# A change to a kernel

A Trainium2 kernel in raw Bass. Each change is traced through the code before it is run; then its result is given, and at the end why.

## The inputs

From the reference program:

~~~python
kernel_name = 'mk_sandwich_d4_jaxref_r8_ea86f2'
~~~

The reference program's inputs, by name, type and shape:

~~~text
L0_attn_x: float32 [8, 512, 128]
L0_attn_wq_w: float32 [128, 128]
L0_attn_wq_b: float32 [128]
L0_attn_wk_w: float32 [128, 128]
L0_attn_wk_b: float32 [128]
L0_attn_wv_w: float32 [128, 128]
L0_attn_wv_b: float32 [128]
L0_attn_wo_w: float32 [128, 128]
L0_attn_wo_b: float32 [128]
L0_attn_qn_w: float32 [8]
L0_attn_kn_w: float32 [8]
L0_ffn_w1_w: float32 [512, 128]
L0_ffn_w1_s: float32 [512]
L0_ffn_w2_w: float32 [512, 128]
L0_ffn_w2_s: float32 [512]
L0_ffn_h1_w: float32 [512, 512]
L0_ffn_h1_s: float32 [512]
L0_ffn_h2_w: float32 [512, 512]
L0_ffn_h2_s: float32 [512]
L0_ffn_w3_w: float32 [128, 512]
L0_ffn_w3_s: float32 [128]
L1_attn_W_qkv: float32 [384, 128]
L1_attn_b_qkv: float32 [384]
L1_ffn_norm_scale: float32 [128]
L1_ffn_gate_w: float32 [32, 128]
L1_ffn_gate_b: float32 [32]
L1_ffn_w1: float32 [32, 256, 128]
L1_ffn_b1: float32 [32, 256]
L1_ffn_w2: float32 [32, 128, 128]
L1_ffn_b2: float32 [32, 128]
L2_attn_norm_in_w: float32 [128]
L2_attn_conv_w: float32 [128, 1, 4]
L2_attn_conv_b: float32 [128]
L2_attn_q_w: float32 [128, 1024]
L2_attn_k_w: float32 [128, 1024]
L2_attn_v_w: float32 [128, 1024]
L2_attn_out_w: float32 [1024, 128]
L2_attn_alpha_w: float32 [128, 1024]
L2_attn_alpha_b: float32 [1024]
L2_attn_beta_w: float32 [128, 16]
L2_attn_beta_b: float32 [16]
L2_attn_head_norm_w: float32 [16, 64]
L2_attn_u1_w: float32 [128, 64]
L2_attn_u1_b: float32 [64]
L2_attn_u2_w: float32 [64, 128]
L2_attn_u2_b: float32 [128]
L2_attn_ff_norm_w: float32 [128]
L2_attn_ff_w1: float32 [128, 512]
L2_attn_ff_w3: float32 [128, 512]
L2_attn_ff_w2: float32 [512, 128]
L2_ffn_ln_w: float32 [128]
L2_ffn_Wg: float32 [128, 8]
L2_ffn_bg: float32 [8]
L2_ffn_W1a: float32 [8, 128, 512]
L2_ffn_b1a: float32 [8, 512]
L2_ffn_W1b: float32 [8, 128, 512]
L2_ffn_b1b: float32 [8, 512]
L2_ffn_W2: float32 [8, 512, 128]
L2_ffn_b2: float32 [8, 128]
L3_attn_Wq: float32 [128, 128]
L3_attn_bq: float32 [128]
L3_attn_Wdown: float32 [128, 32]
L3_attn_bdown: float32 [32]
L3_attn_Wup: float32 [32, 256]
L3_attn_bup: float32 [256]
L3_attn_Wout: float32 [128, 128]
L3_attn_bout: float32 [128]
L3_ffn_Wg: float32 [128, 8]
L3_ffn_gamma: float32 [8, 128]
L3_ffn_beta: float32 [8, 128]
L3_ffn_W1: float32 [8, 128, 512]
L3_ffn_b1: float32 [8, 512]
L3_ffn_W2: float32 [8, 512, 128]
L3_ffn_b2: float32 [8, 128]
~~~

## The kernel

This version passes the check below. Parts that the changes do not touch are left out, as marked.

~~~python
from contextlib import ExitStack
import numpy as np
import concourse.bass as bass
from concourse import mybir
F32 = mybir.dt.float32
I32 = mybir.dt.int32
ALU = mybir.AluOpType
ACT = mybir.ActivationFunctionType
AX = mybir.AxisListType
STAGES = (0, 1, 2, 3, 4, 5, 6, 7)
B, L, D = 8, 512, 128
P = 128
# ... lines 13 to 22 left out
    def link(self, ins):
        ins.then_inc(self.sem, 1)
        self.n += 1
        self.eng.wait_ge(self.sem, self.n)
class Core:
    def __init__(self, nc, ctx, A):
# ... lines 29 to 39 left out
        self.psum = ctx.enter_context(nc.psum_tensor("psum", [P, 8, L], F32))
        self.ps = [self.psum[:, i, :] for i in range(8)]
# ... lines 42 to 49 left out
class Stage:
# ... lines 51 to 54 left out
        core.stage_ctx, core.stage_tag, core.tokens = self.ctx, tag, {}
    def sb(self, name, shape, dt=F32):
        return self.ctx.enter_context(self.c.nc.sbuf_tensor(f"{self.tag}_{name}", shape, dt))
# ... lines 58 to 204 left out
HC = HID // P
# ... lines 206 to 363 left out
def stage_moe(core, tag, E, topk, inner, eps, residual, kind):
# ... lines 365 to 404 left out
    n_ready = [s(f"normed{i}_ready") for i in range(2)]
    logits_ready, ex_ready, ex_done = s("logits_ready"), s("ex_ready"), s("ex_done")
    comb_ready, combT_ps, combT_ready = s("combine_ready"), s("combineT_ps"), s("combineT_ready")
    cb_ready, r_free, consts_ready = s("combine_b2_ready"), s("router_bank_free"), s("consts_ready")
    bank_r = c.ps[6]
    with nc.Block() as block:
# ... lines 411 to 423 left out
        def _(pe):
# ... lines 425 to 447 left out
            def up(u, xb):
# ... lines 449 to 451 left out
                if relu:
                    if u % FC == 0:
                        pe.wait_ge(n_ready[e % 2], 1)
                        pe.sem_clear(n_ready[e % 2])
# ... lines 456 to 465 left out
            def down(u):
# ... lines 467 to 472 left out
                for t in range(TB):
                    r = pe.matmul(c.ps[4 + e % 2][:, t * P:(t + 1) * P], h[:, u % 2, t * P:(t + 1) * P],
                                  wd[u // UQ][:, u % UQ, :], start=(m == 0 and t == 0), stop=(m == FC - 1),
                                  skip_group_check=True)
# ... lines 477 to 517 left out
        def _(a):
# ... lines 519 to 535 left out
            a.wait_ge(consts_ready, 1)
            a.sem_clear(consts_ready)
# ... lines 538 to 579 left out
        def _(v):
# ... lines 581 to 614 left out
            def make_normed(e, b):
                if e < E:
                    v.tensor_scalar(nrm[:, e % 2, :], c.xT[:, bass.ds(b * L, L)], eg[:, e:e + 1], eb[:, e:e + 1],
                                    ALU.mult, ALU.add).then_inc(n_ready[e % 2], 1)
# ... lines 619 to 635 left out
            v.sem_inc(consts_ready, 1)
# ... lines 637 to 700 left out
H, HD = 16, 8
# ... lines 702 to 707 left out
def stage_attn0(core):
# ... lines 709 to 745 left out
    def half(h):
        return slice(h * (P // 2), (h + 1) * (P // 2))
    def out_cols(t):
        return (6, t * (H // 2) * PW) if t < 3 else (7, 0)
    with nc.Block() as block:
# ... lines 751 to 768 left out
        def _(pe):
# ... lines 770 to 783 left out
            def project_v():
                for j in range(NB):
                    for h in range(2):
                        r = pe.matmul(c.psum[half(h), 2 + j // 8, (j % 8) * 64:(j % 8 + 1) * 64], xTp[:, j * QB:j * QB + KW],
# ... lines 788 to 790 left out
            def scores(t):
                pe.wait_ge(s_free, 1)
                pe.sem_clear(s_free)
                for n in range(P // QB):
                    j = t * (P // QB) + n
                    for h in range(2):
                        r = pe.matmul(c.psum[n * QB:(n + 1) * QB, h, :], qT[half(h), j * QB:(j + 1) * QB],
                                      kz[half(h), :, j * QB:j * QB + KW], start=True, stop=True)
# ... lines 799 to 806 left out
            def values(t):
# ... lines 808 to 810 left out
                for i in range(H // 2):
                    for n in range(P // QB):
                        r = pe.matmul(c.psum[n * QB:(n + 1) * QB, bank, at + i * PW:at + (i + 1) * PW],
# ... lines 814 to 862 left out
        def _(a):
# ... lines 864 to 891 left out
            def probs_turned():
                a.wait_ge(pt_ps, 1)
                a.sem_clear(pt_ps)
                a.activation(pT[:].rearrange("p i q -> p (i q)"), c.psum[:, 4:6, :].rearrange("p a n -> p (a n)"),
# ... lines 896 to 902 left out
            with a.Fori(0, B) as b:
                a.wait_ge(v_ps, 1)
                a.sem_clear(v_ps)
                for h in range(2):
                    r = a.activation(vz[half(h), :, :, h * (HD + 1):h * (HD + 1) + HD],
                                     c.psum[half(h), 2:4, :].rearrange("p a (j i d) -> p (a j) i d", i=H // 2, d=HD), ACT.Copy)
# ... lines 909 to 925 left out
        def _(v):
# ... lines 927 to 932 left out
            for h in range(2):
                v.memset(vz[half(h), :, :, h * (HD + 1) + HD:(h + 1) * (HD + 1)], 1.0)
# ... lines 935 to 940 left out
            def unscaled():
                v.wait_ge(qk_ps, 1)
                v.sem_clear(qk_ps)
                ch.link(v.tensor_tensor(raw[:].rearrange("p (t h) d -> p t (h d)", t=TB),
                                        c.psum[:, 2:4, :].rearrange("p a (t n) -> p (a t) n", t=2),
# ... lines 946 to 960 left out
            def masked(t):
                v.wait_ge(s_ready, 1)
                v.sem_clear(s_ready)
                ch.link(v.tensor_tensor(pr[:, t, :, :], c.psum[:, 0:2, :].rearrange("p a (h k) -> p (a h) k", k=KW),
# ... lines 965 to 1004 left out
def stage_attn1(core):
# ... lines 1006 to 1025 left out
    o_ready, y_free = s("out_ready"), s("out_free")
# ... lines 1027 to 1158 left out
def stage_attn3(core):
# ... lines 1160 to 1192 left out
    with nc.Block() as block:
# ... lines 1194 to 1312 left out
        def _(v):
# ... lines 1314 to 1321 left out
            def rotate():
# ... lines 1323 to 1328 left out
                kv = c.psum[:, 1:3, :].rearrange("p a (t n) -> p (a t) n", t=2)
# ... lines 1330 to 1333 left out
                half = HD // 2
                for t in range(TB):
# ... lines 1336 to 1339 left out
                    v.tensor_tensor(x2[:, :, 0:half], x[:, :, half:HD],
                                    sin[:, t, 0:half].unsqueeze(1).broadcast_to((P, 2 * H, half)), ALU.mult)
                    r = v.tensor_tensor(x2[:, :, half:HD], x[:, :, 0:half],
                                        sin[:, t, half:HD].unsqueeze(1).broadcast_to((P, 2 * H, half)), ALU.mult)
# ... lines 1344 to 1389 left out
CH = 64
NC = L // CH
LEVELS = 6
# ... lines 1393 to 1396 left out
WCOLS = 5 * P + 2
def stage_delta_in(core):
# ... lines 1399 to 1406 left out
    hs = st.sb("hs", [P, L])
    bt = st.sb("bt", [P, NC, NPAIR])
# ... lines 1409 to 1411 left out
    with nc.Block() as block:
# ... lines 1413 to 1422 left out
        def _(pe):
# ... lines 1424 to 1426 left out
            with pe.Fori(0, B) as b:
# ... lines 1428 to 1439 left out
                for u in range(NC):
                    for h in range(2):
                        r = pe.matmul(c.psum[h * DH:(h + 1) * DH, 6, u * NPAIR:(u + 1) * NPAIR], hs[:, u * CH:(u + 1) * CH],
# ... lines 1443 to 1450 left out
        def _(a):
# ... lines 1452 to 1454 left out
            with a.Fori(0, B) as b:
# ... lines 1456 to 1462 left out
                a.wait_ge(hs_free, 1)
                a.sem_clear(hs_free)
                a.activation(c.xT[:, bass.ds(b * L, L)], cv[:, 1, :], ACT.Silu, bias=cb[:])
                a.activation(hs[:], cv[:, 1, :], ACT.Silu, bias=cb[:]).then_inc(hs_ready, 1)
                a.wait_ge(b_ready, 1)
                a.sem_clear(b_ready)
                ch.link(a.activation(c.beta[:, :, bass.ds(b * TB, TB), :],
                                     bt[:].rearrange("p (t h) a -> p a t h", h=2), ACT.Sigmoid))
                a.sem_inc(b_done, 1)
            a.wait_ge(hs_free, 1)
            a.sem_clear(hs_free)
        @block.vector
        def _(v):
            ch = Chain(v, core.lasting_sem("dve_chain"))
            ch.reset()
            st.wait_loads(v)
            ch.link(v.memset(hp[:], 0.0))
            v.sem_inc(bank_free, 1)
            with v.Fori(0, B) as b:
                ch.reset()
                pre.dve(v, ch, b)
                v.wait_ge(hp_ready, 1)
                v.sem_clear(hp_ready)
                ch.link(v.tensor_scalar(cv[:, 0, :], hp[:, 0:L], cw[:, 0:1], None, ALU.mult))
                for k in range(1, KCONV):
                    r = v.scalar_tensor_tensor(cv[:, k % 2, :], hp[:, k:k + L], cw[:, k:k + 1],
                                               cv[:, (k + 1) % 2, :], ALU.mult, ALU.add)
                    ch.link(r)
                v.sem_inc(cv_ready, 1)
                v.wait_ge(b_ps, 1)
                v.sem_clear(b_ps)
                ch.link(v.tensor_tensor(bt[:], c.ps[6][:, 0:NC * NPAIR].rearrange("p (u a) -> p u a", u=NC),
                                        bb[:].unsqueeze(1).broadcast_to((P, NC, NPAIR)), ALU.add))
                v.sem_inc(bank_free, 1)
                v.sem_inc(b_ready, 1)
                v.wait_ge(b_done, 1)
                v.sem_clear(b_done)
            v.wait_ge(pre.y_free, 1)
            v.sem_clear(pre.y_free)
            v.memset(c.xn[:], 0.0)
    st.ctx.close()
def stage_delta(core):
    st = Stage(core, "e")
    c, nc, s = core, core.nc, core.sem
    load = st.load
    HC = CH // 2
    low = load("low", [P, LEVELS, HC])
    lowi = st.sb("lowi", [P, LEVELS, HC], I32)
    eye = load("eye", [P, CH])
    eyei = st.sb("eyei", [P, CH], I32)
    ow = load("ow", [P, NPAIR, D])
    hnw = load("hnw", [P, NPAIR])
    ones, hm = st.sb("ones", [P, DH]), st.sb("headmask", [P, 2])
    half_power = st.sb("half_power", [P, 16])
    W, hs = st.sb("w", [P, WCOLS]), st.sb("hs", [P, L])
    sq, kn, kqn, kdn = st.sb("sq", [P, 2, L]), st.sb("kn", [P, L]), st.sb("kqn", [P, 2, L]), st.sb("kdn", [P, 2, L])
    al, be, tail, tailn = st.sb("al", [P, L]), st.sb("be", [P, L]), st.sb("tail", [P, L]), st.sb("tailn", [P, L])
    k, kd, kdH, tH = st.sb("k", [P, L]), st.sb("kd", [P, 2, L]), st.sb("kdH", [P, 2, L]), st.sb("tH", [P, TB])
    N = st.sb("N", [P, LEVELS - 1, L])
    T, TT0, TT, TTH = (st.sb(n, [P, L]) for n in ("T", "TT0", "TT", "TTH"))
    Z, ZX, TX, NA = st.sb("Z", [P, NC, HC]), st.sb("ZX", [P, TB, CH]), st.sb("TX", [P, TB, CH]), st.sb("NA", [P, TB, CH])
    AT, ATX = st.sb("AT", [P, L]), st.sb("ATX", [P, TB, 4, CH])
    ket, bvn, bv = st.sb("ket", [P, NC, DH]), st.sb("bvn", [P, NC, DH]), st.sb("bv", [P, NC, DH])
    owp = st.sb("owp", [P, D])
    S, U = st.sb("S", [P, DH]), st.sb("U", [P, 2, DH])
    y, ysq = st.sb("y", [P, L]), st.sb("ysq", [P, L])
    ssb, rk = st.sb("ssb", [P, 2, TB, 2]), st.sb("rk", [P, TB, 2])
    rq = [st.sb(f"rq{n}", [P, 2 * TB]) for n in range(3)]
    su = st.sb("su", [P, TB, 2])
    w_ready, w_free, hs_ready, hs_free = s("w_ready"), s("w_free"), s("hs_ready"), s("hs_free")
    qk_ps, sq_ready, ss_ps, ss_ready, root_ready = s("qk_ps"), s("sq_ready"), s("ss_ps"), s("ss_ready"), s("root_ready")
    rk_ready, rk_ps, ab_ps, al_ready, be_ready = s("rk_ready"), s("rk_ps"), s("ab_ps"), s("alpha_ready"), s("beta_ready")
    kq_ready, kq_pe, kd_ready = s("kq_ready"), s("kq_to_pe"), s("kd_ready")
    v_ps, bv_read, bv_moved = s("v_ps"), s("v_read"), s("bv_moved")
    k_free, kd_free, even_ready, kn_free = s("k_free"), s("kd_free"), s("even_ready"), s("kn_free")
    d_ps, at_free, gr0_ps, gr_ps, gr_fwd, gr_free = s("diag_ps"), s("AT_free"), s("gram0_ps"), s("gram_ps"), s("gram_seen"), s("gram_free")
    n_ready, lv_ready, z_ps, z_ready = s("N_ready"), s("scaled_ready"), s("Z_ps"), s("Z_ready")
    t_ps, t_copied, t_ready, tt_ready = s("T_ps"), s("T_copied"), s("T_ready"), s("TT_ready")
    l5_act, gx_fwd, nx_ready = s("kd5_to_act"), s("cross_seen"), s("cross_ready")
    zx_ps, zx_ready, tx_ps, tx_ready = s("ZX_ps"), s("ZX_ready"), s("TX_ps"), s("TX_ready")
# ... lines 1543 to 1549 stand in the diff
    def half(h):
        return slice(h * DH, (h + 1) * DH)
    def chunk(u):
        return slice(u * CH, (u + 1) * CH)
    def block(t):
        return slice(t * P, (t + 1) * P)
    def odd(ap, m):
        return ap.rearrange("p (b c) -> p b c", c=2 * m)[:, :, m:2 * m]
    def even(ap, m):
        return ap.rearrange("p (b c) -> p b c", c=2 * m)[:, :, 0:m]
    def tails(l, of=tail):
        if l == 0:
            return al[:]
        at = L - (L >> (l - 1))
        return of[:, at:at + (L >> l)]
    def both_odd(ap, m):
        return ap.rearrange("p n (b c) -> p n b c", c=2 * m)[:, :, :, m:2 * m]
    def both_even(ap, m):
        return ap.rearrange("p n (b c) -> p n b c", c=2 * m)[:, :, :, 0:m]
    chunks = lambda ap: ap.rearrange("p (u n) -> p u n", u=NC)
    eyes = eye[:].unsqueeze(1).broadcast_to((P, NC, CH))
    with nc.Block() as block_:
        @block_.sync
        def _(sp):
            st.issue_loads(sp)
            sp.dma_start(W[:], c.A["e_w"][0:P, :]).then_inc(w_ready, 16)
            with sp.Fori(0, LAST + 1) as i:
                sp.wait_ge(w_free, 1)
                sp.sem_clear(w_free)
                sp.dma_start(W[:], c.A["e_w"][bass.ds((((i + 1) % LAST) // B) * P, P), :]).then_inc(w_ready, 16)
            sp.wait_ge(w_free, 1)
            sp.sem_clear(w_free)
        @block_.gpsimd
        def _(g):
            ch = Chain(g, core.lasting_sem("pool_chain"))
            ch.reset()
            def carry_k(l, src):
                m, nb = 1 << l, L >> (l + 1)
                gate = tails(l).rearrange("p (b o) -> p b o", o=2)[:, :, 1:2].broadcast_to((P, nb, m))
                return g.tensor_tensor(even(k[:], m), even(src[:], m), gate, ALU.mult)
            def carry_kq(l, dst, src):
                m, nb = 1 << l, L >> (l + 1)
                gate = tails(l).rearrange("p (b o) -> p b o", o=2)[:, :, 0:1]
                return g.tensor_tensor(both_odd(dst[:], m), both_odd(src[:], m),
                                       gate.unsqueeze(1).broadcast_to((P, 2, nb, m)), ALU.mult)
            def tail_products():
                for l in range(LEVELS + 1):
                    pairs = tails(l, tailn).rearrange("p (b o) -> p b o", o=2)
                    ch.link(g.tensor_tensor(tails(l + 1, tailn), pairs[:, :, 0], pairs[:, :, 1], ALU.mult))
            def hidden(i):
                g.tensor_copy(hs[:], c.xT[:, bass.ds((i % B) * L, L)]).then_inc(hs_ready, 1)
            def roots():
                g.wait_ge(ss_ready, 1)
                g.sem_clear(ss_ready)
                flat_ss = ssb[:].rearrange("p n t h -> p (n t h)")
                g.tensor_tensor(flat_ss, flat_ss, half_power[:], ALU.pow).then_inc(root_ready, 1)
            def gated_queries():
                g.wait_ge(al_ready, 1)
                g.sem_clear(al_ready)
                return g.tensor_tensor(kdn[:, 1, :], kqn[:, 1, :], al[:], ALU.mult)
            def gated_keys():
                g.wait_ge(kq_ready, 1)
                g.sem_clear(kq_ready)
                return g.tensor_tensor(kdn[:, 0, :], kqn[:, 0, :], al[:], ALU.mult)
            def carry(l):
                g.wait_ge(gr_ps, 1)
                g.sem_clear(gr_ps)
                g.sem_inc(gr_fwd, 1)
                r = carry_kq(l, kd, kd)
                if l + 1 == LEVELS:
                    r.then_inc(l5_act, 1)
                carry_k(l, k).then_inc(lv_ready, 1)
            g.memset(half_power[:], 0.5)
            for t in (AT, T, TTH, k, tailn):
                g.memset(t[:], 0.0)
            for t in (NA, ket, bv, ATX, kdH):
                g.memset(t[:], 0.0)
            g.memset(tH[:], 0.0)
            ch.link(g.memset(N[:], 0.0))
            g.sem_inc(kdh_done, 1)
            g.sem_inc(rs_ready, 1)
            hidden(0)
            roots()
            gated_queries()
            ch.link(gated_keys())
            g.sem_inc(kd_ready, 1)
            g.sem_inc(kd_free, 1)
            tail_products()
            with g.Fori(0, LAST + 1) as i:
                ch.reset()
                g.wait_ge(k_free, 1)
                g.sem_clear(k_free)
                carry_k(0, kn)
                carry_kq(0, kd, kdn).then_inc(lv_ready, 1)
                ch.link(g.tensor_copy(tail[:], tailn[:]))
                carry(1)
                g.sem_inc(kn_free, 1)
                g.wait_ge(hs_free, 1)
                g.sem_clear(hs_free)
                hidden(i + 1)
                g.tensor_copy(owp[:], ow[:, bass.ds(((i + LAST - 1) % LAST) // B, 1), :].rearrange("p o d -> p (o d)"))
                carry(2)
                carry(3)
                roots()
                carry(4)
                gated_queries()
                tail_products()
                carry(5)
                gated_keys().then_inc(kd_ready, 1)
                g.wait_ge(su_ready, 1)
                g.sem_clear(su_ready)
                flat_su = su[:].rearrange("p t h -> p (t h)")
                g.tensor_tensor(flat_su, flat_su, c.mhalf[:, 0:2 * TB], ALU.pow).then_inc(rs_ready, 1)
                g.wait_ge(gr_ps, 1)
                g.sem_clear(gr_ps)
                g.sem_inc(gx_fwd, 1)
                carry_k(LEVELS, k).then_inc(ks_done, 1)
                carry_kq(LEVELS, kdH, kd).then_inc(kdh_done, 1)
                g.tensor_copy(tH[:], tails(LEVELS + 1)).then_inc(kd_free, 1)
            g.wait_ge(hs_free, 1)
            g.sem_clear(hs_free)
        @block_.tensor
        def _(pe):
            st.wait_loads(pe)
            pe.wait_ge(consts_ready, 1)
            pe.sem_clear(consts_ready)
            def diagonal():
                pe.wait_ge(ket_ready, 1)
                pe.sem_clear(ket_ready)
                for u in range(NC):
                    for h in range(2):
                        r = pe.matmul(c.psum[half(h), X_, chunk(u)], kn[half(h), chunk(u)], kqn[half(h), 1, chunk(u)],
                                      start=True, stop=True)
                r.then_inc(d_ps, 1)
            def gram(l, keys, gated, done):
                m = 1 << l
                free = gr_free if l else nx_ready
                pe.wait_ge(free, 1)
                pe.sem_clear(free)
                for u in range(NC):
                    for h in range(2):
                        r = pe.matmul(c.psum[half(h), G_, chunk(u)], keys[half(h), chunk(u)],
                                      both_odd(gated[half(h), :, chunk(u)], m), start=True, stop=True)
                r.then_inc(done, 1)
            def scaled_gram(l):
                pe.wait_ge(lv_ready, 1)
                pe.sem_clear(lv_ready)
                gram(l, k, kd, gr_ps)
            def cross_gram():
                pe.wait_ge(lv_ready, 1)
                pe.sem_clear(lv_ready)
                pe.wait_ge(gr_free, 1)
                pe.sem_clear(gr_free)
                for t in range(TB):
                    for h in range(2):
# ... lines 1705 to 1718 stand in the diff
                pe.wait_ge(t_ready, 1)
                pe.sem_clear(t_ready)
                for u in range(NC):
                    for h in range(2):
                        r = pe.matmul(c.psum[half(h), Z_, u * HC:(u + 1) * HC], N[half(h), l - 1, chunk(u)],
                                      even(T[half(h), chunk(u)], 1 << l), start=True, stop=True)
                r.then_inc(z_ps, 1)
            def t_step(l):
                pe.wait_ge(z_ready, 1)
                pe.sem_clear(z_ready)
                if l > 1:
                    pe.wait_ge(tt_ready, 1)
                    pe.sem_clear(tt_ready)
                left = (TT0, TT, TT, TT, TTH)[l - 1]
                for u in range(NC):
                    for h in range(2):
                        r = pe.matmul(even(c.psum[half(h), T_, chunk(u)], 1 << l), left[half(h), chunk(u)], Z[half(h), u, :],
                                      start=False, stop=False, skip_group_check=True)
                r.then_inc(t_ps, 1)
            def cross_z():
                pe.wait_ge(t_ready, 1)
                pe.sem_clear(t_ready)
                for t in range(TB):
                    for h in range(2):
                        r = pe.matmul(c.psum[half(h), Z_, chunk(t)], NA[half(h), t, :], T[half(h), chunk(2 * t)], start=True, stop=True)
                r.then_inc(zx_ps, 1)
            def cross_t():
                pe.wait_ge(zx_ready, 1)
                pe.sem_clear(zx_ready)
                pe.wait_ge(tt_ready, 1)
                pe.sem_clear(tt_ready)
                for t in range(TB):
                    for h in range(2):
                        r = pe.matmul(c.psum[half(h), Z_, chunk(TB + t)], ZX[half(h), t, :], TTH[half(h), chunk(2 * t + 1)],
                                      start=True, stop=True)
                r.then_inc(tx_ps, 1)
            def solve(t):
                if t == 0:
                    pe.wait_ge(tx_ready, 1)
                    pe.sem_clear(tx_ready)
                else:
                    pe.wait_ge(r_ready, 1)
                    pe.sem_clear(r_ready)
                for h in range(2):
                    pe.matmul(c.psum[half(h), H_, P:P + DH], TTH[half(h), chunk(2 * t)], bv[half(h), 2 * t, :], start=True, stop=True)
                for h in range(2):
                    pe.matmul(c.psum[half(h), H_, P + DH:2 * P], TX[half(h), t, :], bv[half(h), 2 * t, :], start=True, stop=False)
                for h in range(2):
                    r = pe.matmul(c.psum[half(h), H_, P + DH:2 * P], TTH[half(h), chunk(2 * t + 1)], bv[half(h), 2 * t + 1, :],
                                  start=False, stop=True)
                r.then_inc(u_ps, 1)
            def state_and_output(t):
                pe.wait_ge(u_ready, 1)
                pe.sem_clear(u_ready)
                if t + 1 < TB:
                    for n in range(2):
                        for h in range(2):
                            r = pe.matmul(c.psum[half(h), H_, 2 * P:2 * P + DH], ket[half(h), 2 * t + n, :], U[half(h), n, :],
                                          start=(n == 0), stop=(n == 1))
                    r.then_inc(s_ps, 1)
                for h in range(2):
                    pe.matmul(c.psum[half(h), O_, block(t)], U[half(h), 0, :], ATX[half(h), t, 0:2, :],
                              start=(t == 0), stop=False, skip_group_check=True)
                for h in range(2):
                    r = pe.matmul(c.psum[half(h), O_, chunk(2 * t + 1)], U[half(h), 1, :], ATX[half(h), t, 2, :],
                                  start=False, stop=True, skip_group_check=True)
                if t + 1 == TB:
                    r.then_inc(o_ps, 1)
            def from_state(t):
                if t == 1:
                    pe.wait_ge(kdh_done, 1)
                    pe.sem_clear(kdh_done)
                pe.wait_ge(s_ready, 1)
                pe.sem_clear(s_ready)
                for n in range(2):
                    for h in range(2):
                        r = pe.matmul(c.psum[half(h), H_, chunk(n)], kdH[half(h), 0, chunk(2 * t + n)], S[half(h), :],
                                      start=True, stop=True)
                r.then_inc(p_ps, 1)
                for h in range(2):
                    pe.matmul(c.psum[half(h), O_, block(t)], S[half(h), :], kdH[half(h), 1, block(t)],
                              start=True, stop=False, skip_group_check=True)
            def project_qk():
                pe.wait_ge(w_ready, 16)
                pe.sem_clear(w_ready)
                pe.wait_ge(hs_ready, 1)
                pe.sem_clear(hs_ready)
                for n in range(2):
                    r = pe.matmul(c.ps[Q_ + n][:], W[:, n * P:(n + 1) * P], hs[:], start=True, stop=True)
                r.then_inc(qk_ps, 1)
            def square_sums():
                pe.wait_ge(sq_ready, 1)
                pe.sem_clear(sq_ready)
                for n in range(2):
                    for t in range(TB):
                        at = 2 * (n * TB + t)
                        r = pe.matmul(c.ps[X_][:, at:at + 2], sq[:, n, block(t)], hm[:], start=True, stop=True)
                r.then_inc(ss_ps, 1)
            def project_gates():
                for n in range(2):
                    r = pe.matmul(c.ps[Q_ + n][:], W[:, (2 + n) * P:(3 + n) * P], hs[:], start=True, stop=True)
                r.then_inc(ab_ps, 1)
            def key_norms():
                pe.wait_ge(rk_ready, 1)
                pe.sem_clear(rk_ready)
                for h in range(2):
                    r = pe.matmul(c.psum[half(h), X_, :], ones[:], sq[:, h, :], start=True, stop=True)
                r.then_inc(rk_ps, 1)
            def project_v():
                for u in range(NC):
                    for h in range(2):
                        r = pe.matmul(c.psum[half(h), Q_, chunk(u)], hs[:, chunk(u)], W[:, 4 * P + h * DH:4 * P + (h + 1) * DH],
                                      start=True, stop=True)
                r.then_inc(v_ps, 1)
            def head_sums():
                pe.wait_ge(kq_pe, 1)
                pe.sem_clear(kq_pe)
                pe.wait_ge(y_ready, 1)
                pe.sem_clear(y_ready)
                for t in range(TB):
                    r = pe.matmul(c.ps[X_][:, 2 * t:2 * t + 2], ysq[:, block(t)], hm[:], start=True, stop=True)
                r.then_inc(sy_ps, 1)
            def output():
                pe.wait_ge(bv_read, 1)
                pe.sem_clear(bv_read)
                for t in range(TB):
                    for h in range(2):
                        r = pe.matmul(c.ps[Q_ + h][:, block(t)], y[half(h), block(t)],
                                      owp[half(h), :], start=True, stop=True)
                r.then_inc(out_ps, 1)
            def keys_by_tokens():
                pe.wait_ge(ks_done, 1)
                pe.sem_clear(ks_done)
                for u in range(NC):
                    for h in range(2):
                        r = pe.matmul(c.psum[half(h), X_, chunk(u)], k[half(h), chunk(u)], eye[half(h), :], start=True, stop=True)
                r.then_inc(ke_ps, 1)
            project_qk()
            square_sums()
            project_gates()
# ... lines 1859 to 1864 stand in the diff
            pe.sem_inc(out_ps, 1)
            def step():
                pe.wait_ge(kd_ready, 1)
                pe.sem_clear(kd_ready)
                gram(0, kn, kdn, gr0_ps)
# ... lines 1870 to 1876 stand in the diff
                solve(0)
                z_step(1)
                state_and_output(0)
                scaled_gram(2)
                from_state(1)
                t_step(1)
                solve(1)
                pe.wait_ge(out_free, 1)
                pe.sem_clear(out_free)
                project_qk()
                z_step(2)
                state_and_output(1)
                scaled_gram(3)
                from_state(2)
                t_step(2)
                solve(2)
                square_sums()
                project_gates()
                z_step(3)
                state_and_output(2)
                scaled_gram(4)
                from_state(3)
                t_step(3)
                solve(3)
                key_norms()
                z_step(4)
                state_and_output(3)
                scaled_gram(5)
                project_v()
                t_step(4)
                head_sums()
                z_step(5)
                output()
                cross_gram()
                t_step(5)
                keys_by_tokens()
            with pe.Fori(0, (LAST + 1) // UNROLL):
                for _ in range(UNROLL):
                    step()
            for token in (nx_ready, t_ready, tt_ready, ket_ready, kdh_done, kd_ready):
                pe.wait_ge(token, 1)
                pe.sem_clear(token)
        @block_.scalar
        def _(a):
            st.wait_loads(a)
            a.sem_inc(nx_ready, 1)
            a.sem_inc(t_ready, 1)
            a.sem_inc(ket_ready, 1)
            a.sem_inc(at_free, 1)
            def squares():
                a.wait_ge(qk_ps, 1)
                a.sem_clear(qk_ps)
                a.activation(sq[:], c.psum[:, Q_:Q_ + 2, :], ACT.Square)
            def raw_qk():
                a.activation(kqn[:, 1, :], c.ps[Q_][:], ACT.Copy)
                a.activation(kn[:], c.ps[K_][:], ACT.Copy).then_inc(sq_ready, 1)
            def gate_alpha():
                a.wait_ge(ab_ps, 1)
                a.sem_clear(ab_ps)
                a.activation(al[:], c.ps[Q_][:], ACT.Sigmoid, bias=W[:, 5 * P:5 * P + 1]).then_inc(al_ready, 1)
# ... lines 1937 to 1944 stand in the diff
                    a.activation(even(T[:], 1 << l), even(c.ps[T_][:], 1 << l), ACT.Copy).then_inc(t_ready, 1)
                    a.drain().then_inc(t_copied, 1)
            def z_copy():
                a.wait_ge(z_ps, 1)
                a.sem_clear(z_ps)
                a.activation(flat(Z), c.ps[Z_][:, 0:NC * HC], ACT.Copy).then_inc(z_ready, 1)
            def u_copy():
                a.wait_ge(u_ps, 1)
                a.sem_clear(u_ps)
                a.activation(flat(U), c.ps[H_][:, P:2 * P], ACT.Copy).then_inc(u_ready, 1)
            squares()
            raw_qk()
            gate_alpha()
            gate_beta()
            a.sem_inc(bv_moved, 1)
            with a.Fori(0, LAST + 1) as i:
                a.wait_ge(kd_free, 1)
                a.sem_clear(kd_free)
                a.activation(odd(k[:], 1), odd(kn[:], 1), ACT.Copy).then_inc(k_free, 1)
                a.wait_ge(zx_ps, 1)
                a.sem_clear(zx_ps)
                a.activation(flat(ZX), c.ps[Z_][:, 0:TB * CH], ACT.Copy).then_inc(zx_ready, 1)
                a.activation(both_even(kd[:], 1), both_even(kdn[:], 1), ACT.Copy).then_inc(even_ready, 1)
                t_copy(0)
                u_copy()
                z_copy()
                t_copy(1)
                u_copy()
                squares()
                z_copy()
                a.wait_ge(kn_free, 1)
                a.sem_clear(kn_free)
                raw_qk()
                t_copy(2)
                u_copy()
                z_copy()
                gate_alpha()
                t_copy(3)
                gate_beta()
                u_copy()
                a.activation(flat(bv), flat(bvn), ACT.Copy).then_inc(bv_moved, 1)
                z_copy()
                a.wait_ge(o_ps, 1)
                a.sem_clear(o_ps)
                a.activation(y[:], c.ps[O_][:], ACT.Copy)
                a.activation(ysq[:], c.ps[O_][:], ACT.Square).then_inc(y_ready, 1)
                t_copy(4)
                a.wait_ge(l5_act, 1)
                a.sem_clear(l5_act)
                a.activation(both_even(kdH[:], CH), both_even(kd[:], CH), ACT.Copy)
                z_copy()
                a.wait_ge(gx_fwd, 1)
                a.sem_clear(gx_fwd)
                cross = c.ps[G_].rearrange("p (t n j) -> p t n j", n=2, j=CH)
                a.activation(NA[:], cross[:, :, 0, :], ACT.Copy)
                a.activation(ATX[:, :, 1, :], cross[:, :, 1, :], ACT.Copy).then_inc(nx_ready, 1)
                t_copy(5)
                a.activation(ATX[:].rearrange("p t (a b) j -> p t a b j", b=2)[:, :, :, 0, :],
                             AT[:].rearrange("p (t a j) -> p t a j", a=2, j=CH), ACT.Copy).then_inc(at_free, 1)
                a.wait_ge(ke_ps, 1)
                a.sem_clear(ke_ps)
                a.activation(flat(ket), c.ps[X_][:], ACT.Copy).then_inc(ket_ready, 1)
            a.wait_ge(kd_free, 1)
            a.sem_clear(kd_free)
        @block_.vector
        def _(v):
            ch = Chain(v, core.lasting_sem("dve_chain"))
            ch.reset()
            v.memset(ones[:], 1.0)
            v.memset(su[:], 0.0)
            v.memset(rq[1][:], 1.0)
            ch.link(v.memset(hm[:], 0.0))
            for h in range(2):
                v.memset(hm[half(h), h:h + 1], 1.0)
            st.wait_loads(v)
            v.tensor_copy(lowi[:], low[:])
            v.tensor_copy(eyei[:], eye[:])
            v.tensor_tensor(ow[:], ow[:], hnw[:].unsqueeze(2).broadcast_to((P, NPAIR, D)), ALU.mult)
            ch.link(v.tensor_copy(chunks(TT0[:]), eyes))
            v.sem_inc(consts_ready, 1)
            v.sem_inc(tt_ready, 1)
            def masked(l, seen):
                m = 1 << l
                nb = HC // m
                v.wait_ge(seen, 1)
                v.sem_clear(seen)
                gr = c.ps[G_].rearrange("p (u n b c) -> p u n b c", n=2, u=NC, c=m)
# ... lines 2032 to 2038 stand in the diff
            def transposed(l):
                v.wait_ge(t_copied, 1)
                v.sem_clear(t_copied)
                if l < LEVELS - 1:
                    v.transpose((TTH if l == LEVELS - 2 else TT)[:], T[:]).then_inc(tt_ready, 1)
                    return
                for h in range(2):
                    lo = h * DH
                    r = v.transpose(chunks(TTH[lo:lo + HC, :])[:, :, HC:], chunks(T[lo + HC:lo + DH, :])[:, :, 0:HC])
                r.then_inc(tt_ready, 1)
            def state(t):
                v.wait_ge(s_ps, 1)
                v.sem_clear(s_ps)
                new = c.ps[H_][:, 2 * P:2 * P + DH]
                r = v.scalar_tensor_tensor(S[:], S[:], tH[:, t:t + 1], new, ALU.mult, ALU.add) if t else v.tensor_copy(S[:], new)
                r.then_inc(s_ready, 1)
            def residual(t):
                v.wait_ge(p_ps, 1)
                v.sem_clear(p_ps)
                own = flat(bv)[:, block(t)]
                v.tensor_tensor(own, own, c.ps[H_][:, 0:P], ALU.add).then_inc(r_ready, 1)
            def accumulate(i, h, ts):
                for t in ts:
                    acc = c.xn[:, bass.ds(((i + B - 2) % B) * TB + t, 1), :].rearrange("p o d -> p (o d)")
                    r = v.scalar_tensor_tensor(acc, c.ps[Q_ + h][:, block(t)], su[:, t, h:h + 1], acc, ALU.mult, ALU.add)
                return r
            def sums_in():
                v.wait_ge(ss_ps, 1)
                v.sem_clear(ss_ps)
                v.tensor_copy(ssb[:].rearrange("p n t h -> p (n t h)"), c.ps[X_][:, 0:4 * TB]).then_inc(ss_ready, 1)
            def norms():
                v.wait_ge(root_ready, 1)
                v.sem_clear(root_ready)
                ch.link(v.tensor_scalar(ssb[:], ssb[:], DELTA_EPS, None, ALU.add))
                nq = ssb[:, 0].rearrange("p t h -> p (t h)")
                v.scalar_tensor_tensor(rq[2][:], nq, DELTA_EPS, nq, ALU.mult, ALU.mult)
                ch.link(v.reciprocal(rk[:], ssb[:, 1]))
            def key_scales(h):
                return v.tensor_tensor(sq[:, h, :].rearrange("p (t n) -> p t n", t=TB),
                                       c.ident[:].unsqueeze(1).broadcast_to((P, TB, P)),
                                       rk[:, :, h:h + 1].broadcast_to((P, TB, P)), ALU.mult)
            def normed_keys():
                v.wait_ge(rk_ps, 1)
                v.sem_clear(rk_ps)
                ch.link(v.tensor_tensor(kn[:], kn[:], c.ps[X_][:], ALU.mult))
                v.wait_ge(be_ready, 1)
                v.sem_clear(be_ready)
                ch.link(v.scalar_tensor_tensor(kqn[:, 0, :], kn[:], -1.0, be[:], ALU.mult, ALU.mult))
                v.sem_inc(kq_pe, 1)
                v.sem_inc(kq_ready, 1)
            def values(i):
                v.wait_ge(bv_moved, 1)
                v.sem_clear(bv_moved)
                v.wait_ge(v_ps, 1)
                v.sem_clear(v_ps)
                v.sem_inc(hs_free, 1)
                v.sem_inc(w_free, 1)
                beta = flat(c.beta[:, :, :, :].rearrange("p a t h -> p a (t h)"))[
                    :, bass.ds(((i % LAST) // B) * B * NC + (i % B) * NC, NC)]
                v.tensor_tensor(bvn[:], c.ps[Q_].rearrange("p (u d) -> p u d", d=DH),
                                beta.unsqueeze(2).broadcast_to((P, NC, DH)), ALU.mult).then_inc(bv_read, 1)
            sums_in()
            norms()
            key_scales(0)
            key_scales(1).then_inc(rk_ready, 1)
            normed_keys()
            values(0)
            with v.Fori(0, LAST + 1) as i:
                ch.reset()
                rest = masked(0, gr0_ps)
                v.wait_ge(at_free, 1)
                v.sem_clear(at_free)
                rest()
                v.wait_ge(tx_ps, 1)
                v.sem_clear(tx_ps)
                v.tensor_copy(flat(TX), c.ps[Z_][:, TB * CH:]).then_inc(tx_ready, 1)
                v.wait_ge(rs_ready, 1)
                v.sem_clear(rs_ready)
                v.wait_ge(out_ps, 1)
                v.sem_clear(out_ps)
# ... lines 2119 to 2126 left out
                ch.link(v.copy_predicated(chunks(AT[:]), eyei[:].unsqueeze(1).broadcast_to((P, NC, CH)), chunks(c.ps[X_])))
# ... lines 2128 to 2130 left out
                accumulate(i, 1, (2, 3)).then_inc(out_free, 1)
# ... lines 2132 to 2158 left out
            v.wait_ge(out_ps, 1)
            v.sem_clear(out_ps)
# ... lines 2161 to 2314 left out
        core = Core(nc, ctx, A)
# ... lines 2316 to 2341 left out
def layout(I):
    A = {"x": I["L0_attn_x"].reshape(B * L, D), "ident": np.eye(P, dtype=np.float32)}
# ... lines 2344 to 2347 left out
    A.update(a0_wqk=np.concatenate([f("wq_w").T, f("wk_w").T], 1),
# ... lines 2349 to 2351 left out
             a0_headmask=np.tile(np.repeat(np.eye(H // 2, dtype=np.float32), HD, axis=0), (2, 1)),
             a0_window=np.where(np.stack([seen, seen & ~early], 1), 0.0, NEG).astype(np.float32))
    f = lambda n: I["L0_ffn_" + n]
    A.update(f0_w1=f("w1_w").T, f0_w2=f("w2_w").T, f0_s1=columns(f("w1_s")), f0_s2=columns(f("w2_s")),
             f0_g1=columns(f("h1_s")), f0_g2=columns(f("h2_s")), f0_h1=kmajor(f("h1_w").T),
             f0_h2=kmajor(f("h2_w").T), f0_w3=kmajor(f("w3_w").T), f0_s3=rows(f("w3_s")))
# ... lines 2358 to 2364 left out
    A.update(a1_wq=w[0:D].T, a1_wk=w[D:2 * D].T, a1_wv=w[2 * D:].T, a1_bq=columns(bias[0:D]),
             a1_bk=columns(bias[D:2 * D]), a1_bv=rows(bias[2 * D:]),
             a1_causal=np.where(i[None, :] <= i[:, None], 0.0, NEG).astype(np.float32))
    f = lambda n: I["L2_attn_" + n]
    A.update(d_gamma=columns(f("norm_in_w")), d_cw=f("conv_w").reshape(D, KCONV), d_cb=columns(f("conv_b")),
             d_betaw=f("beta_w").reshape(D, NPAIR, 2).transpose(0, 2, 1).reshape(D, 2 * NPAIR),
             d_betab=np.repeat(f("beta_b").reshape(NPAIR, 2).T, DH, axis=0))
# ... lines 2372 to 2381 left out
    A.update(e_hnw=columns(f("head_norm_w").reshape(-1)), e_low=np.stack(masks, 1).astype(np.float32), e_ow=f("out_w").reshape(NPAIR, P, D).transpose(1, 0, 2),
             e_eye=np.tile(np.eye(CH, dtype=np.float32), (2, 1)))
    A.update(g_u1=f("u1_w"), g_u1b=f("u1_b").reshape(RANK, 1), g_u2=f("u2_w"), g_u2b=rows(f("u2_b")),
             g_w1=f("ff_w1"), g_w3=f("ff_w3"), g_w2=kmajor(f("ff_w2")), g_gamma=columns(f("ff_norm_w")))
    f = lambda n: I["L3_attn_" + n]
    up, bup = f("Wup").reshape(LAT, H, 2, HD), f("bup").reshape(H, 2, HD)
    A.update(a3_wq=f("Wq"), a3_bqk=rows(np.stack([f("bq"), bup[:, 0].reshape(D)])).reshape(P, 2, D),
             a3_wd=f("Wdown"), a3_bd=f("bdown").reshape(LAT, 1),
             a3_wkv=up.transpose(0, 2, 1, 3).reshape(LAT, 2 * D), a3_bv=rows(bup[:, 1].reshape(D)),
             a3_wo=f("Wout"), a3_bo=rows(f("bout")))
# ... lines 2392 to 2394 left out
    A.update(a3_cos=tiles(np.concatenate([np.cos(ang), np.cos(ang)], 1)),
             a3_sin=tiles(np.concatenate([-np.sin(ang), np.sin(ang)], 1)))
    f = lambda n: I["L1_ffn_" + n]
    A.update(m1_gate=f("gate_w").T, m1_gate_b=rows(f("gate_b")), m1_b2=f("b2"), m1_gamma=columns(f("norm_scale")),
             m1_ba=f("b1")[:, 0::2].reshape(UNITS, P).T, m1_bb=f("b1")[:, 1::2].reshape(UNITS, P).T)
# ... lines 2400 to 2403 left out
    A.update(m2_gate=f("Wg"), m2_gate_b=rows(f("bg")), m2_b2=f("b2"), m2_gamma=columns(f("ln_w")),
             m2_ba=f("b1a").reshape(UNITS, P).T, m2_bb=f("b1b").reshape(UNITS, P).T)
# ... lines 2406 to 2409 left out
    A.update(m3_gate=f("Wg"), m3_gate_b=np.zeros((P, 8), np.float32), m3_b2=f("b2"), m3_eg=f("gamma").T,
             m3_eb=f("beta").T, m3_ba=f("b1").reshape(UNITS, P).T)
# ... lines 2412 to 2424 left out
~~~

## The check

Each version is built for the chip and then run in the instruction-level simulator with its race detector on. The run must end, and the outputs must be finite and agree with the reference within bounds. A version can fail by a data race, a semaphore race, a deadlock, NaN or inf, wrong values, a read of memory that it has not written, or a refusal by the build. The simulator fills memory that was never written with NaN and refuses most reads of bytes that still belong to an earlier tile.

## Change 1, to the kernel above

~~~diff
--- before.py
+++ after.py
@@ -1543,7 +1543,7 @@
     ks_done, ke_ps, ket_ready, kdh_done = s("ks_done"), s("ke_ps"), s("ket_ready"), s("kdH_done")
     u_ps, u_ready, s_ps, s_ready, p_ps, r_ready = s("U_ps"), s("U_ready"), s("S_ps"), s("S_ready"), s("P_ps"), s("R_ready")
     o_ps, y_ready, sy_ps, su_ready, rs_ready = s("O_ps"), s("y_ready"), s("ysum_ps"), s("ysum_ready"), s("scale_ready")
-    out_ps, out_free, consts_ready = s("out_ps"), s("out_free"), s("consts_ready")
+    out_ps, out_free, consts_ready, t0_ready = s("out_ps"), s("out_free"), s("consts_ready"), s("T0_ready")
     Z_, T_, G_, H_, O_, Q_, K_, X_ = range(8)
     LAST = B * NPAIR
     UNROLL = 5
@@ -1705,14 +1705,6 @@
                         r = pe.matmul(c.psum[half(h), G_, block(t)], k[half(h), chunk(2 * t)], kd[half(h), :, chunk(2 * t + 1)],
                                       start=True, stop=True)
                 r.then_inc(gr_ps, 1)
-            def first_step():
-                pe.wait_ge(n_ready, 1)
-                pe.sem_clear(n_ready)
-                for u in range(NC):
-                    for h in range(2):
-                        r = pe.matmul(c.psum[half(h), T_, chunk(u)], TT0[half(h), chunk(u)], eye[half(h), :],
-                                      start=(u == 0), stop=False, skip_group_check=True)
-                r.then_inc(t_ps, 1)
             def z_step(l):
                 pe.wait_ge(n_ready, 1)
                 pe.sem_clear(n_ready)
@@ -1859,6 +1851,7 @@
             key_norms()
             pe.wait_ge(kq_pe, 1)
             pe.sem_clear(kq_pe)
+            pe.matmul(c.ps[T_][:], W[:, 0:P], hs[:], start=True, stop=True)
             project_v()
             pe.wait_ge(bv_read, 1)
             pe.sem_clear(bv_read)
@@ -1870,7 +1863,6 @@
                 cross_z()
                 diagonal()
                 cross_t()
-                first_step()
                 pe.wait_ge(even_ready, 1)
                 pe.sem_clear(even_ready)
                 scaled_gram(1)
@@ -1937,8 +1929,9 @@
             def gate_beta():
                 a.activation(be[:], c.ps[K_][:], ACT.Sigmoid, bias=W[:, 5 * P + 1:5 * P + 2]).then_inc(be_ready, 1)
             def t_copy(l):
-                a.wait_ge(t_ps, 1)
-                a.sem_clear(t_ps)
+                token = t_ps if l else t0_ready
+                a.wait_ge(token, 1)
+                a.sem_clear(token)
                 if l == 0:
                     a.activation(T[:], c.ps[T_][:], ACT.Copy).then_inc(t_ready, 1)
                 else:
@@ -2032,7 +2025,8 @@
                 wide = lambda ap: ap.rearrange("p (b c) -> p b c", c=m).unsqueeze(1).broadcast_to((P, NC, nb, m))
                 cols = lambda ap: ap.rearrange("p (u b c) -> p u b c", u=NC, c=2 * m)[:, :, :, m:2 * m]
                 if l == 0:
-                    v.copy_predicated(cols(TT0[:]), wide(lowi[:, 0, :]), gr[:, :, 0]).then_inc(n_ready, 1)
+                    ch.link(v.copy_predicated(cols(TT0[:]), wide(lowi[:, 0, :]), gr[:, :, 0]))
+                    v.transpose(c.ps[T_], TT0[:]).then_inc(t0_ready, 1)
                 else:
                     v.tensor_tensor(cols(N[:, l - 1, :]), gr[:, :, 0], wide(low[:, l, :]), ALU.mult).then_inc(n_ready, 1)
                 return lambda: v.copy_predicated(cols(AT[:]), wide(lowi[:, l, :]), gr[:, :, 1]).then_inc(gr_free, 1)
~~~

### Trace

1. Hunks in the diff's order.
 - Token `t0_ready` = s("T0_ready") is added.
 - `first_step` is removed: it waited on `n_ready`, read TT0 and `eye`, wrote bank T_ (bank 1), and incremented `t_ps`.
 - The PE prologue gains `pe.matmul(c.ps[T_][:], W[:, 0:P], hs[:], start=True, stop=True)`.
 - The call `first_step()` after `cross_t()` is dropped.
 - `t_copy(0)` waits on and clears `t0_ready` instead of `t_ps`.
 - `masked(0, …)` links its `copy_predicated` and then issues `v.transpose(c.ps[T_], TT0[:]).then_inc(t0_ready, 1)`; the `n_ready` increment for l = 0 goes.

2. Token counts per trip. `n_ready`: `masked(1..5)` gives five increments, `z_step(1..5)` takes five; the sixth pair, masked(0)/first_step, is gone on both sides. `t_ps`: `t_step(1..5)` against `t_copy(1..5)`. `t0_ready`: one increment, one wait and clear. `t_ready`: six increments from t_copy(0..5); six waits from cross_z and z_step(1..5), with the initial 1 carried to the final token wait. All four return to their start value each trip.

3. Can two `n_ready` increments pile up? masked(1) answers scaled_gram(1), which PE issues after the previous trip's z_step(5). masked(2) answers scaled_gram(2), issued after z_step(1) has cleared. The pattern holds through l = 5, so each increment follows the preceding clear.

4. Can `t_copy(0)` raise `t_ready` before cross_z has consumed the old 1? The removed matmul used to put t_copy(0) behind cross_z, and t0_ready now depends only on `gr0_ps`, from gram(0), ahead of cross_z. But ACT runs `a.wait_ge(zx_ps, 1)` before t_copy(0) in every trip, and zx_ps is raised by cross_z's last matmul, after its clear. The same wait protects T itself, which cross_z reads as `T[half(h), chunk(2 * t)]` and t_copy(0) overwrites.

5. T is also read by VectorE in transposed(5). Formerly tt_ready → cross_t → first_step → t_ps ordered ACT's overwrite. Now t0_ready comes from a later VectorE instruction. Where is transposed(5)? Its lines are left out of the loop text, but cross_t of trip i+1 needs the tt_ready it raises, and VectorE's wait on tx_ps follows masked(0) and `rest()`, with no transposed call between. So it runs in trip i, before the next masked(0). The Trainium skill's VectorE page says the next operation does not start until the pipe has emptied; its exception for unheld instructions is covered here because copy_predicated is semaphore-linked between them. The read is over before t0_ready.

6. Overwriting bank T_ in trip i+1. The last users in trip i are PE's t_step(5) and ACT's t_copy(5). t_step(5) raises t_ps; t_copy(5) waits for it, reads the bank, and `a.drain().then_inc(t_copied, 1)` follows. transposed(5) waits on t_copied, so VectorE reaches the next transpose only afterwards. Neither a data race nor a bank conflict arises. The same chain puts the next t0_ready increment after ACT's clear of the previous one.

7. Within a trip: transpose → t0_ready → t_copy(0) reads bank T_ → t_ready → PE z_step(1) → z_ps → z_copy → z_ready → t_step(1) writes bank T_. Every pair of engines on the bank is ordered. t_step(1) also reads TT0 as `left`; copy_predicated precedes the transpose through `ch.link`, so the same chain covers the loss of the n_ready wait in first_step. The link also covers the same-engine read-after-write on TT0.

8. First trip against the new prologue matmul. PE issues it before project_v; VectorE's values(0) waits on v_ps before the loop. Matmuls complete in order, so the transpose comes after it. Its operands: project_qk waited on w_ready and hs_ready. W and hs are released by w_free and hs_free only inside values(0), after v_ps. Shapes: K = 128, M = 128, N = 512 fp32, one full bank.

9. Do t_step's `start=False` matmuls add to the VectorE-written data? The Trainium skill's PSUM page says VectorE writes neither set nor clear the written bits, and that a matmul without the first flag adds where the bit is set. The prologue matmul sets the bits on all four quadrants and all 512 columns. In the loop only t_step writes this bank by PE, with start=False, so no clear occurs. In trip 1, a middle trip and the last, the seed is added to. The prologue's own values are wholly overwritten by the [128, 512] transpose.

10. Is the transpose the same matrix? The removed matmul gave TT0[chunk].T over 64×64. VectorE transposes 32×32 blocks separately. TT0 starts as the identity, and at m = 1 only odd columns at the level-0 mask change. The mask-building lines are left out; however, transposed(1..4) already use the block transpose on T through later levels, so level 0 fits inside diagonal 32×32 blocks. Off-diagonal 32×32 blocks are then zero and the two transposes agree.

11. Legality. Output is fp32 in PSUM, satisfying the 4-byte write rule; input is one SBUF tensor, so no quadrant mix. `c.ps[T_]` is already an access pattern of [P, 512], as used bare in `c.ps[G_].rearrange`. The skill's transpose table lists VectorE's as going to SBUF, without forbidding a PSUM output; the general access table permits VectorE fp32 writes to PSUM. The builder's acceptance cannot be settled from printed lines. The token allocator is left out too; one more token is a small addition.

12. Progress: masked(0) needs gr0_ps only; gram(0) needs kd_ready and nx_ready as before. ACT's t_copy(0) needs nothing later from PE. No cycle is formed.

13. Weighing: no fault found. The riskiest new access is the VectorE transpose into bank T_ followed by accumulating matmuls; it is closed by the prologue matmul with start=True over the whole bank and by t_copied before the next trip. A refusal of the PSUM output is the remaining doubt. The forecast is a pass.

Verdict before the run: it passes the check (chance of passing: 84 in 100).

### Result

The version passed the check. It also gave the right result on a Trainium2 chip.

## Why change 1 passed

A near version failed with a data race:

~~~text
RaceCondition: Single-core race (core 0)
WRITE(e_w) without proper synchronization with prior op READ(e_w) which is PE instruction #4632, but this WRITE is only synchronized with PE instructions through #4631. The current op is SDMA packets on HWDGE queue of SP (qSPDynamicHW) engines 0,1,2,3,4,5,6,7,8,9,10,11,12,13,14,15 (#56 on engine 0).
Prior Instruction I-3858 :  PE Matmult out=[dt.float32@psum_set+512:[[4096, 128], [1, 512]]] in=[dt.float32@e_hs_set:[[512, 128], [1, 512]], dt.float32@e_w_set:[[642, 128], [1, 128]]] start_tensor_calc=True stop_tensor_calc=True tile_size=(128, 128) tile_position=(0, 0) 
[cut]
~~~

From that version to this one:

~~~diff
--- before.py
+++ after.py
@@ -1852,6 +1852,6 @@
             pe.wait_ge(kq_pe, 1)
             pe.sem_clear(kq_pe)
+            pe.matmul(c.ps[T_][:], W[:, 0:P], hs[:], start=True, stop=True)
             project_v()
-            pe.matmul(c.ps[T_][:], W[:, 0:P], hs[:], start=True, stop=True)
             pe.wait_ge(bv_read, 1)
             pe.sem_clear(bv_read)
~~~

The added prologue matmul reads `W` and `hs`, and both are soon handed back to their writers. It has no increment of its own. It is safe because it stands before `project_v()`, whose last matmul carries `r.then_inc(v_ps, 1)`. The Trainium skill's TensorE page says matmuls complete in program order, so `v_ps` covers it. `values(0)` waits on `v_ps` before `v.sem_inc(hs_free, 1)` and `v.sem_inc(w_free, 1)`, and only after `w_free` does SP reload `W`.

The near version put the same matmul after `project_v()`. `v_ps` could then rise while it still read `W`. The message names the pair: the DMA write of `e_w` against PE instruction #4632, a read of `e_w_set` and `e_hs_set` into bank 1, with synchronization only through #4631. The rule, that a release must follow the last reader, comes from code and message together.

The matmul is there for its written bits; no run without it is shown. By the PSUM page, VectorE writes do not change them, and `t_step` uses `start=False`. The full-bank `start=True` matmul sets them once, and no later printed matmul clears them in the loop, so each `t_step` adds to the seed from `v.transpose(c.ps[T_], TT0[:])`.

The trace in hindsight. The forecast was right. Step 8 decided it: the prologue matmul precedes `project_v()`, and `W` and `hs` are released only after `v_ps`. Step 9 gives the second half, the written bits. Recounted: five `t_ps`, one `t0_ready` and six `t_ready` increments per trip, each matched by its waits; the five `n_ready` waits are printed, but the calls of `masked(1)` to `masked(5)` that should match them are left out, so steps 2 and 3 infer those. Step 10 rested on left-out mask lines and on left-out calls of `transposed`; the right values are consistent with its claim for these inputs. Step 11 left open whether a VectorE transpose may write PSUM; the build accepted it, and the chip run gave the right result.

To carry over. When an added matmul without its own increment reads buffers that a later token releases, check that it is issued before the matmul carrying that token. When VectorE seeds a PSUM bank for `start=False` matmuls, check which earlier matmul set the written bits and that none clears them.
